# Edge-key comparison rows moved from PE broadcasts in PSUM to a DRAM bounce with broadcast loads into SBUF, with the SP load order and the DVE duplicate-search schedule changed to match

A Trainium2 kernel in raw Bass, reviewed for correctness before it was run.

## The reference

~~~python
import numpy as np
import jax
import jax.numpy as jnp
def _softmax(x, axis=-1):
    return jax.nn.softmax(x, axis=axis)
def _gelu(x):
    return jax.nn.gelu(x, approximate=True)
def _silu(x):
    return jax.nn.silu(x)
def _sigmoid(x):
    return jax.nn.sigmoid(x)
def _layernorm(x, axis=-1, eps=1e-05):
    m = jnp.mean(x, axis=axis, keepdims=True)
    v = jnp.var(x, axis=axis, keepdims=True)
    return (x - m) / jnp.sqrt(v + eps)
def _scatter_add(tgt, idx, src, axis=0):
    return tgt.at[idx].add(src)
def _segment_sum(src, seg, n):
    return jax.ops.segment_sum(src, seg, n)
kernel_name = 'mk_gnn_ffn_d1_gnn_r8_fc57de'
def setup_inputs(seed: int=0):
    np.random.seed(seed)
    _w = jnp.asarray
    def _rec_inputs():
        import jax
        import jax.numpy as jnp
        _gk = jax.random.key(seed)
        x = -0.0005963 + 1.001 * jax.random.normal(jax.random.fold_in(_gk, 1), (384, 1024), jnp.float32)
        _s = jax.random.randint(jax.random.fold_in(_gk, 2), (3072,), 0, 384, jnp.int32)
        _d = jax.random.randint(jax.random.fold_in(_gk, 3), (3072,), 0, 384, jnp.int32)
        _loop = jnp.arange(384, dtype=jnp.int32)
        src = jnp.concatenate([_s, _d, _loop])
        dst = jnp.concatenate([_d, _s, _loop])
        _o = jnp.argsort(dst, stable=True)
        src = src[_o]
        dst = dst[_o]
        edge_type_5 = jax.random.randint(jax.random.fold_in(_gk, 12), (6528,), 0, 5, jnp.int32)
        return (x, src, dst, edge_type_5)
    x, src, dst, edge_type_5 = _rec_inputs()
    def _L0_gnn_setup():
        import jax, jax.numpy as jnp
        import numpy as np
        N = 384
        E = 12288
        IN_F = 1024
        OUT_F = 1024
        H = 16
        D = OUT_F // H
        NUM_ETYPES = 4
        def _build_mask(edge_index, edge_type, edge_type_weights, dtype):
            src, dst = (edge_index[0], edge_index[1])
            w = jax.nn.softplus(edge_type_weights)
            mask = jnp.full((N, N), -jnp.inf, dtype=dtype)
            mask = mask.at[src, dst].set(w[edge_type - 1])
            diag = jnp.diagonal(mask)
            idx = jnp.arange(N)
            mask = mask.at[idx, idx].set(jnp.where(jnp.isneginf(diag), w[3], diag))
            return mask
        key = jax.random.key(seed)
        ks = jax.random.split(key, 20)
        p = lambda k, shape: jax.random.normal(k, shape, dtype=jnp.float32) * 0.02
        return {'x': jax.random.normal(ks[0], (N, IN_F), dtype=jnp.float32), 'edge_index': jax.random.randint(ks[1], (2, E), 0, N), 'edge_type': jax.random.randint(ks[2], (E,), 1, NUM_ETYPES + 1), 'edge_type_weights': jnp.ones((NUM_ETYPES,), jnp.float32) + 0.1 * jax.random.normal(ks[3], (NUM_ETYPES,), dtype=jnp.float32), 'wq': p(ks[4], (OUT_F, IN_F)), 'bq': p(ks[5], (OUT_F,)), 'wk': p(ks[6], (OUT_F, IN_F)), 'bk': p(ks[7], (OUT_F,)), 'wv': p(ks[8], (OUT_F, IN_F)), 'bv': p(ks[9], (OUT_F,)), 'wiq': p(ks[10], (OUT_F, OUT_F)), 'biq': p(ks[11], (OUT_F,)), 'wik': p(ks[12], (OUT_F, OUT_F)), 'bik': p(ks[13], (OUT_F,)), 'wiv': p(ks[14], (OUT_F, OUT_F)), 'biv': p(ks[15], (OUT_F,)), 'wo': p(ks[16], (OUT_F, OUT_F)), 'bo': p(ks[17], (OUT_F,))}
    _L0_gnn_all = _L0_gnn_setup()
    _L0_gnn_in = {k: v for k, v in _L0_gnn_all.items() if k in ('edge_type_weights', 'wq', 'bq', 'wk', 'bk', 'wv', 'bv', 'wiq', 'biq', 'wik', 'bik', 'wiv', 'biv', 'wo', 'bo')}
    del _L0_gnn_all
    def _L0_ffn_setup():
        import jax, jax.numpy as jnp
        import numpy as np
        QMAX = 127.0
        def _ste_round(v):
            return v + jax.lax.stop_gradient(jnp.round(v) - v)
        def _act_fake_quant(x, clip_factor):
            scale = jax.nn.sigmoid(clip_factor) * jnp.max(jnp.abs(x)) / QMAX
            return jnp.clip(_ste_round(x / scale), -QMAX - 1.0, QMAX) * scale
        def _weight_fake_quant(w):
            scale = jnp.max(jnp.abs(w), axis=1, keepdims=True) / QMAX
            return jnp.clip(_ste_round(w / scale), -QMAX - 1.0, QMAX) * scale
        key = jax.random.key(seed)
        k1, k2, k3, k4 = jax.random.split(key, 4)
        B, S, H, I = (8, 1024, 1024, 352)
        return {'x': jax.random.normal(k1, (B, S, H), dtype=jnp.float32), 'clip_x': jnp.full((1,), 4.0, dtype=jnp.float32), 'clip_down': jnp.full((1,), 4.0, dtype=jnp.float32), 'w_gate': jax.random.normal(k2, (I, H), dtype=jnp.float32) * 0.02, 'w_up': jax.random.normal(k3, (I, H), dtype=jnp.float32) * 0.02, 'w_down': jax.random.normal(k4, (H, I), dtype=jnp.float32) * 0.02}
    _L0_ffn_all = _L0_ffn_setup()
    _L0_ffn_in = {k: v for k, v in _L0_ffn_all.items() if k in ('clip_x', 'clip_down', 'w_gate', 'w_up', 'w_down')}
    del _L0_ffn_all
    return {'x': x, 'src': src, 'dst': dst, 'edge_type_5': edge_type_5, 'L0_gnn_edge_type_weights': _L0_gnn_in['edge_type_weights'], 'L0_gnn_wq': _L0_gnn_in['wq'], 'L0_gnn_bq': _L0_gnn_in['bq'], 'L0_gnn_wk': _L0_gnn_in['wk'], 'L0_gnn_bk': _L0_gnn_in['bk'], 'L0_gnn_wv': _L0_gnn_in['wv'], 'L0_gnn_bv': _L0_gnn_in['bv'], 'L0_gnn_wiq': _L0_gnn_in['wiq'], 'L0_gnn_biq': _L0_gnn_in['biq'], 'L0_gnn_wik': _L0_gnn_in['wik'], 'L0_gnn_bik': _L0_gnn_in['bik'], 'L0_gnn_wiv': _L0_gnn_in['wiv'], 'L0_gnn_biv': _L0_gnn_in['biv'], 'L0_gnn_wo': _L0_gnn_in['wo'], 'L0_gnn_bo': _L0_gnn_in['bo'], 'L0_ffn_clip_x': _L0_ffn_in['clip_x'], 'L0_ffn_clip_down': _L0_ffn_in['clip_down'], 'L0_ffn_w_gate': _L0_ffn_in['w_gate'], 'L0_ffn_w_up': _L0_ffn_in['w_up'], 'L0_ffn_w_down': _L0_ffn_in['w_down']}
def reference(x, src, dst, edge_type_5, L0_gnn_edge_type_weights, L0_gnn_wq, L0_gnn_bq, L0_gnn_wk, L0_gnn_bk, L0_gnn_wv, L0_gnn_bv, L0_gnn_wiq, L0_gnn_biq, L0_gnn_wik, L0_gnn_bik, L0_gnn_wiv, L0_gnn_biv, L0_gnn_wo, L0_gnn_bo, L0_ffn_clip_x, L0_ffn_clip_down, L0_ffn_w_gate, L0_ffn_w_up, L0_ffn_w_down):
    import jax
    import jax.numpy as jnp
    def _L0_gnn_ref(x, edge_index, edge_type, edge_type_weights, wq, bq, wk, bk, wv, bv, wiq, biq, wik, bik, wiv, biv, wo, bo):
        import jax, jax.numpy as jnp
        import numpy as np
        N = 384
        E = 12288
        IN_F = 1024
        OUT_F = 1024
        H = 16
        D = OUT_F // H
        NUM_ETYPES = 4
        def _build_mask(edge_index, edge_type, edge_type_weights, dtype):
            src, dst = (edge_index[0], edge_index[1])
            w = jax.nn.softplus(edge_type_weights)
            mask = jnp.full((N, N), -jnp.inf, dtype=dtype)
            mask = mask.at[src, dst].set(w[edge_type - 1])
            diag = jnp.diagonal(mask)
            idx = jnp.arange(N)
            mask = mask.at[idx, idx].set(jnp.where(jnp.isneginf(diag), w[3], diag))
            return mask
        q = x @ wq.T + bq
        k = x @ wk.T + bk
        v = x @ wv.T + bv
        q2 = (q @ wiq.T + biq).reshape(N, H, D).transpose(1, 0, 2)
        k2 = (k @ wik.T + bik).reshape(N, H, D).transpose(1, 0, 2)
        v2 = (v @ wiv.T + biv).reshape(N, H, D).transpose(1, 0, 2)
        mask = _build_mask(edge_index, edge_type, edge_type_weights, x.dtype)
        scale = 1.0 / np.sqrt(D).astype(np.float32)
        scores = jnp.einsum('hnd,hmd->hnm', q2, k2) * scale + mask[None]
        attn = jax.nn.softmax(scores, axis=-1)
        out = jnp.einsum('hnm,hmd->hnd', attn, v2)
        out = out.transpose(1, 0, 2).reshape(N, OUT_F)
        return out @ wo.T + bo
    def _L0_ffn_ref(x, clip_x, clip_down, w_gate, w_up, w_down):
        import jax, jax.numpy as jnp
        import numpy as np
        QMAX = 127.0
        def _ste_round(v):
            return v + jax.lax.stop_gradient(jnp.round(v) - v)
        def _act_fake_quant(x, clip_factor):
            scale = jax.nn.sigmoid(clip_factor) * jnp.max(jnp.abs(x)) / QMAX
            return jnp.clip(_ste_round(x / scale), -QMAX - 1.0, QMAX) * scale
        def _weight_fake_quant(w):
            scale = jnp.max(jnp.abs(w), axis=1, keepdims=True) / QMAX
            return jnp.clip(_ste_round(w / scale), -QMAX - 1.0, QMAX) * scale
        xq = _act_fake_quant(x, clip_x[0])
        gate = jnp.einsum('bsh,ih->bsi', xq, _weight_fake_quant(w_gate))
        up = jnp.einsum('bsh,ih->bsi', xq, _weight_fake_quant(w_up))
        h = _act_fake_quant(jax.nn.silu(gate) * up, clip_down[0])
        return jnp.einsum('bsi,hi->bsh', h, _weight_fake_quant(w_down))
    edge_index = jnp.stack([src, dst])
    x = x + _L0_gnn_ref(_layernorm(x, axis=-1), edge_index, edge_type_5, L0_gnn_edge_type_weights, L0_gnn_wq, L0_gnn_bq, L0_gnn_wk, L0_gnn_bk, L0_gnn_wv, L0_gnn_bv, L0_gnn_wiq, L0_gnn_biq, L0_gnn_wik, L0_gnn_bik, L0_gnn_wiv, L0_gnn_biv, L0_gnn_wo, L0_gnn_bo)
    x = x + _L0_ffn_ref(_layernorm(x, axis=-1)[None], L0_ffn_clip_x, L0_ffn_clip_down, L0_ffn_w_gate, L0_ffn_w_up, L0_ffn_w_down)[0]
    return x
_drawn_inputs = setup_inputs
def setup_inputs(seed=0):
    import zlib
    import numpy as np
    out = dict(_drawn_inputs(seed))
    spreads = {}
    factors = {'L0_gnn_edge_type_weights': 5.653,
     'L0_gnn_wq': 4.047,
     'L0_gnn_bq': 8.0,
     'L0_gnn_wk': 4.03,
     'L0_gnn_bk': 8.0,
     'L0_gnn_bv': 4.995,
     'L0_gnn_wiq': 4.0,
     'L0_gnn_biq': 8.0,
     'L0_gnn_wik': 4.014,
     'L0_gnn_bik': 8.0,
     'L0_gnn_biv': 3.63}
    for name, (base, spread) in spreads.items():
        noise = np.random.default_rng([zlib.crc32(name.encode()), seed]).standard_normal(out[name].shape)
        drawn = base * np.exp(spread * noise) if base else spread * noise
        out[name] = jnp.asarray(drawn.astype(out[name].dtype))
    for name, factor in factors.items():
        out[name] = (out[name] * factor).astype(out[name].dtype)
    return out
~~~

## The kernel before

This version passed the check below.

Parts that the change does not touch are left out, as marked.

~~~python
from contextlib import ExitStack
import concourse.bass as bass
from concourse import mybir
F32 = mybir.dt.float32
F32R = mybir.dt.float32r
BF16 = mybir.dt.bfloat16
F16 = mybir.dt.float16
I32 = mybir.dt.int32
I8 = mybir.dt.int8
ALU = mybir.AluOpType
ACT = mybir.ActivationFunctionType
X_AXIS = mybir.AxisListType.X
AXES = (X_AXIS, mybir.AxisListType.XY)
P = 128
N = 384
NT = N // P
C = 1024
KT = C // P
D = 64
HC = C // 2
E = 6528
EC = 56
GROUPS = 13
LISTS = 3
PER_LIST = E // P // LISTS
I_F = 352
I_TILES = [(0, P), (P, P), (2 * P, I_F - 2 * P)]
IT = len(I_TILES)
RING = 4
STAGE = 4
PIECES = [slice(q * C // 4, (q + 1) * C // 4) for q in range(4)]
CV, CIV, CQ, CK, CPAIR, CO = 0, 8, 16, 24, 32, 48
CHUNKS = 56
BACK = 31
AHEAD = 2
BY_ACT, BY_DVE = (0, 2, 4, 5, 6, 7), (1, 3)
MAGIC = 1.5 * 2.0 ** 23
HALF = 1536.0
HALF_BITS = 0x6600
NO_EDGE = -1e30
LEAST_WEIGHT = 1e-30
QMAX = 127.0
LN_EPS = 1e-5
ROOT_C = 32.0
SCALE = 1.0 / D ** 0.5
BIAS_V, BIAS_Q, BIAS_K, BIAS_IQ, BIAS_IK, BIAS_IV = (KT * i for i in range(6))
def gnn_ffn(nc, x, weights, biases, bias_o, edge_cols, edge_rows, edge_w, clips,
            w_gate_up, w_down, codes, out):
    with ExitStack() as ctx:
        def sb(name, shape, dt):
            return ctx.enter_context(nc.sbuf_tensor(name, shape, dt))
        def sem(name):
            return ctx.enter_context(nc.semaphore(name))
        X = sb("X", [P, NT, C], F32)
        XT = [sb(f"XT{i}", [P, KT, N], F32R) for i in range(2)]
        AT = [sb(f"AT{i}", [P, KT, N], F32R) for i in range(2)]
        QT = [sb(f"QT{i}", [P, KT, N], F32R) for i in range(2)]
# ... lines 58 to 61 left out
        PT = [[sb(f"PT{h}{i}", [P, NT, N], F32R) for i in range(2)] for h in range(2)]
        Q2 = [[sb(f"Q2{b}{i}", [P, N], F32R) for i in range(2)] for b in range(2)]
        K2 = [sb(f"K2{i}", [P, N], F32R) for i in range(2)]
        ROWS = [slice(h * D, h * D + D) for h in range(2)]
        VA = [sb(f"VA{h}", [P, NT, P], F32R) for h in range(2)]
        guT = sb("guT", [P, KT, 2 * I_F], BF16)
        wdN = sb("wdN", [P, KT, I_F], BF16)
        ident = sb("ident", [P, P], F32)
        wide = sb("wide", [P, 5 * P], BF16)
        tri = sb("tri", [P, P], BF16)
        place = sb("place", [P, EC], I32)
        last_stats = sb("last_stats", [P, 3, 6], F32)
        bounds = sb("bounds", [P, 4], F32)
        bias = sb("bias", [P, 6 * KT], F32)
        edges = sb("edges", [P, 3, EC], I32)
        erow = sb("erow", [2 * EC, P], I32)
        rows = sb("rows", [2 * EC, P], F16)
        sel = sb("sel", [2 * EC, EC], F16)
        later = sb("later", [P, 8, P], BF16)
        turner = sb("turner", [P, P], F16)
        minus = sb("minus", [P, 1], F32)
        eps = sb("eps", [P, 1], F32)
        unclip = sb("unclip", [P, 1], F32)
        scaled_inv = sb("scaled_inv", [P, NT], F32)
        fsc = sb("fsc", [P, 3, 2 * 4, 2], F32)
        ecol = sb("ecol", [P, 8, EC], F32)
        dup = sb("dup", [P, EC], F32)
        diag = sb("diag", [P, P], F32)
        ew = sb("ew", [P, 8, 4], F32)
# ... lines 91 to 99 left out
        gmx = sb("gmx", [P, 13], F32)
        nmean = sb("nmean", [P, NT], F32)
        PS = ctx.enter_context(nc.psum_tensor("PS", [P, 8, HC], F32))
        PROJ, TPOSE, OUT = 0, 2, 1
        def score_bank(p, h, m):
            return 2 + h * NT + m if p < 7 else 2 + (2 * m + h) % 4
        def turn_bank(p, h, m):
            return 2 + h * NT + m if p < 7 else 2 + (h * NT + m) % 4
        INNER_V = ((7, 6, 5), (0, 1, 4))
        KEYS = 4
        gu_in = [V2[:, 0:2, HC:C], scratch[:, 0:C].rearrange("p (b c) -> p b c", b=2), V2[:, 0:2, 0:HC]]
        dn_in = [V2[:, 2, HC:HC + I_F], scratch[:, C:C + I_F], V2[:, 2, 0:I_F]]
        gu_half = [a.bitcast(F16).rearrange("p b (c two) -> p b c two", two=2)[:, :, :, 0] for a in gu_in]
        dn_half = [a.bitcast(F16).rearrange("p (c two) -> p c two", two=2)[:, :, 0] for a in dn_in]
        FFN_BUF = (2, 0, 1, 2, 0, 1, 0, 1)
        FFN_LANDED = (32, 32, 32, 48, 64, 64, 96, 80)
        SM = [scratch[:, h * NT * N:(h + 1) * NT * N].rearrange("p (t n) -> p t n", t=NT) for h in range(2)]
        mask = scratch[:, 2 * NT * N:3 * NT * N].rearrange("p (t n) -> p t n", t=NT)
        bo_bc = scratch[:, C + I_F:2 * C + I_F]
# ... lines 119 to 121 left out
        at += IT * N // 2
        units = [area.rearrange("p (k n) -> p k n", k=4)
                 for area in [V2[:, u // 2, u % 2 * HC:(u % 2 + 1) * HC] for u in range(4)]
                 + [stage[:, 1, u * HC:(u + 1) * HC] for u in range(2)]]
        unit_q = [unit[:, 0, :].bitcast(I8).rearrange("p (k n) -> p k n", k=4) for unit in units]
        sig, hid = V2[:, :, 0:N], V2[:, :, HC:HC + N]
        hid_q = [V2[:, i, C - P:C - P + N // 4].bitcast(I8) for i in range(IT)]
        down_t = [sig[:, j, :] for j in range(NT)] + [stage[:, 0:2, :].rearrange("p s c -> p (s c)")[:, j * N:(j + 1) * N]
                                                      for j in range(KT - NT)]
        blank = scratch[:, 3 * C:3 * C + N].rearrange("p (a n) -> p a n", a=1)
        tables = [scratch[:, 0:NT * N], scratch[:, NT * N:2 * NT * N],
                  PT[0][0][:, :, :].rearrange("p t n -> p (t n)").bitcast(F32)]
        mask_flat = scratch[:, 2 * NT * N:3 * NT * N]
        gu_ps = PS[:, 2, :].bitcast(F16).rearrange("p (k i) -> p k i", k=KT)
        DN_BANK = (6, 2, 0)
# ... lines 137 to 139 left out
        WO, GATE, UP, DOWN, RED = ((0, 6), (7, 4), (5, (2, 4))), (2, 5, 1), (0, 7, 3), ((6, 2, 5, 1), (4, 0, 7, 3)), (5, 4)
        TURNED = ((1, 0, 7), (3, 6, 4))
        V_BANK = (7, 6, 0, 1, 0, 1, 0, 1)
        FIRST = (4, 5, 6, 0, 1, 2, 3, 7)
# ... lines 144 to 157 left out
        x_in = [sem(f"x_in{i}") for i in range(NT)]
        edges_in = sem("edges_in")
        small_in = sem("small_in")
        bc_in = sem("bc_in")
        bo_added = sem("bo_added")
        consts = sem("consts")
        dve_chain = sem("dve_chain")
        act_chain = sem("act_chain")
        sums_in = sem("sums_in")
        var_ready = sem("var_ready")
        root_ready = sem("root_ready")
        y_ready = sem("y_ready")
        t_full = sem("t_full")
        t_high = sem("t_high")
        t_low = sem("t_low")
        proj_high = sem("proj_high")
        proj_low = sem("proj_low")
        acc_free = sem("acc_free")
        rows_ready = sem("rows_ready")
        cols_ready = sem("cols_ready")
        blank_ready = sem("blank_ready")
        kind_ready = sem("kind_ready")
        codes_blank = [sem(f"codes_blank{b}") for b in range(LISTS)]
        place_ready = sem("place_ready")
        scattered = [sem(f"scattered{b}") for b in range(LISTS)]
        code_back = [sem(f"code_back{b}") for b in range(LISTS)]
        pool_chain = sem("pool_chain")
        key_full = sem("key_full")
        key_used = sem("key_used")
        ffn_in = [sem(f"ffn_in{i}") for i in range(3)]
        iv_full = sem("iv_full")
        ffn_q = sem("ffn_q")
        ffn_full = sem("ffn_full")
        ffn_evac = sem("ffn_evac")
        down_packed = sem("down_packed")
        down_full = sem("down_full")
        down_ready = sem("down_ready")
# ... lines 195 to 233 left out
        class Chain:
            def __init__(self, eng, s):
                self.eng, self.sem, self.n = eng, s, 0
            def link(self, ins):
                ins.then_inc(self.sem, 1)
                self.n = self.n + 1
            def join(self):
                self.eng.wait_ge(self.sem, self.n)
            def step(self, ins):
                self.link(ins)
                self.join()
        block = ctx.enter_context(nc.Block())
        @block.sync
        def _(sp):
            def load(c, slot):
                sp.dma_start(stage[:, slot, :], weights[bass.ds(c, 1), :, :].rearrange("c p n -> p (c n)")
                             ).then_inc(stage_in[slot], 16)
            def load_ffn(s, taken):
                if taken:
                    sp.wait_ge(ffn_evac, taken)
                i, j = s // 4, s % 4
                buf = FFN_BUF[s]
                if j < IT:
                    sp.dma_start(gu_in[buf], w_gate_up[IT * i + j:IT * i + j + 1, :, :].rearrange(
                        "s p (b n) -> p (s b) n", b=2)).then_inc(ffn_in[buf], 16)
                sp.dma_start(dn_in[buf], w_down[s:s + 1, :, :].rearrange("s p n -> p (s n)")
                             ).then_inc(ffn_in[buf], 16)
            for t in range(NT):
                sp.dma_start(X[:, t, :], x[t * P:(t + 1) * P, :]).then_inc(x_in[t], 16)
            for c in range(STAGE):
                load(c, c)
            sp.wait_ge(blank_ready, 1)
            for b in range(LISTS):
                sp.dma_start(codes[b].rearrange("(m p n) -> p m n", m=NT, p=P), blank.to_broadcast([P, NT, N])
                             ).then_inc(codes_blank[b], 16)
            def chunks(first, last):
                with sp.Fori(first // STAGE, last // STAGE) as i:
                    for j in range(STAGE):
                        sp.wait_ge(w_low, STAGE * i + (j - STAGE + 1))
                        load(STAGE * i + j, j)
            def next_chunk(c):
                sp.wait_ge(w_low, c - STAGE + 1)
                load(c, c % STAGE)
            sp.wait_ge(t_full, KT)
            load_ffn(0, 0)
            load_ffn(1, 0)
            next_chunk(4)
            load_ffn(2, 0)
            next_chunk(5)
            for c in range(6, 10):
                next_chunk(c)
            for c in range(10, 13):
                next_chunk(c)
            load_ffn(3, 1)
            next_chunk(13)
            load_ffn(4, 2)
            load_ffn(5, 3)
            next_chunk(14)
            next_chunk(15)
            load_ffn(6, 4)
            next_chunk(16)
            load_ffn(7, 5)
            for c in range(17, 20):
                next_chunk(c)
            chunks(20, CHUNKS)
            for q in range(KT // 2):
                cs = slice(2 * q * P, 2 * (q + 1) * P)
                sp.wait_ge(y_out, 2 * q + 2)
                sp.dma_start(out.rearrange("(m p) c -> p m c", p=P)[:, :, cs], X[:, :, cs]).then_inc(out_done, 16)
            sp.wait_ge(out_done, 16 * (KT // 2))
        @block.gpsimd
        def _(pool):
            pool.memset(ident[:, :], 0.0).then_inc(consts, 1)
            pool.memset(wide[:, :], 0.0).then_inc(consts, 1)
            pool.memset(tri[:, :], 1.0).then_inc(consts, 1)
            pool.memset(minus[:, :], -HALF).then_inc(consts, 1)
            for w in range(4):
                ins = pool.memset(kinds[:, w:w + 1], float(w))
            ins.then_inc(consts, 1)
            pool.wait_ge(consts, 5)
            pool.affine_select(out=ident[:, :], in_=ident[:, :], compare_op=ALU.not_equal, fill=1.0,
                               base=0, pattern=[[-1, P]], channel_multiplier=1).then_inc(consts, 1)
            pool.affine_select(out=wide[:, 2 * P:3 * P], in_=wide[:, 2 * P:3 * P], compare_op=ALU.not_equal,
                               fill=1.0, base=0, pattern=[[-1, P]], channel_multiplier=1).then_inc(consts, 1)
            pool.affine_select(out=tri[:, :], in_=tri[:, :], compare_op=ALU.is_ge,
                               fill=0.0, base=-1, pattern=[[1, P]], channel_multiplier=-1).then_inc(consts, 1)
            pool.memset(gmx[:, 4:4 + IT], 0.0)
            pool.memset(eps[:, :], 0.25 * LN_EPS)
            pool.memset(fsc[:, :, :, :], 1.0)
            pool.memset(turner[:, :], 0.0).then_inc(consts, 1)
            pool.memset(sel[:, :], 0.0).then_inc(consts, 1)
            pool.wait_ge(consts, 10)
            pool.affine_select(out=turner[:, :], in_=turner[:, :], compare_op=ALU.not_equal, fill=1.0,
                               base=0, pattern=[[-1, P]], channel_multiplier=1).then_inc(consts, 1)
            pool.memset(blank, 0.0).then_inc(blank_ready, 1)
            chain = Chain(pool, pool_chain)
            chain.step(pool.affine_select(out=sel[:, :], in_=sel[:, :], compare_op=ALU.not_equal, fill=float(N),
                                          base=0, pattern=[[-1, EC]], channel_multiplier=1))
            pool.affine_select(out=sel[:, :], in_=sel[:, :], compare_op=ALU.not_equal, fill=1.0,
                               base=-EC, pattern=[[-1, EC]], channel_multiplier=1).then_inc(rows_ready, 1)
            SRC, DST, KEY, TYP, NEG, VAL, SPARE = range(7)
            pool.wait_ge(edges_in, 2 * 16)
            pool.tensor_copy(rows[:, :], erow[:, :]).then_inc(rows_ready, 1)
            chain.link(pool.tensor_copy(ecol[:, SRC, :], edges[:, 0, :]))
            chain.link(pool.tensor_copy(ecol[:, DST, :], edges[:, 1, :]))
            chain.step(pool.tensor_scalar(ecol[:, TYP, :], edges[:, 2, :], 4.0, -1.0, ALU.min, ALU.add))
            chain.link(pool.tensor_scalar(ecol[:, KEY, :], ecol[:, SRC, :], float(N), None, ALU.mult))
            chain.step(pool.tensor_scalar(ecol[:, NEG, :], ecol[:, TYP, :], 0.0, 4.0, ALU.is_lt, ALU.mult))
            chain.link(pool.tensor_tensor(ecol[:, KEY, :], ecol[:, KEY, :], ecol[:, DST, :], ALU.add))
            chain.step(pool.tensor_tensor(ecol[:, TYP, :], ecol[:, TYP, :], ecol[:, NEG, :], ALU.add))
            pool.sem_inc(cols_ready, 1)
            def edge_values():
                parts = (VAL, NEG, SPARE, SPARE + 1)
                pool.wait_ge(kind_ready, 1)
                for w, to in enumerate(parts):
                    chain.link(pool.tensor_scalar(ecol[:, to, :], ecol[:, TYP, :], float(w), ew[:, 5, w:w + 1],
                                                  ALU.is_equal, ALU.mult))
                chain.join()
                chain.link(pool.tensor_tensor(ecol[:, VAL, :], ecol[:, VAL, :], ecol[:, NEG, :], ALU.add))
                chain.step(pool.tensor_tensor(ecol[:, SPARE, :], ecol[:, SPARE, :], ecol[:, SPARE + 1, :], ALU.add))
                chain.step(pool.tensor_tensor(ecol[:, VAL, :], ecol[:, VAL, :], ecol[:, SPARE, :], ALU.add))
            def low(c, slot):
                pool.wait_ge(w_high, c + 1)
# ... lines 357 to 366 left out
            for i in range(PER_LIST):
                for b in range(LISTS):
# ... lines 369 to 371 left out
                    else:
                        pool.wait_ge(codes_blank[b], 16)
                    pool.indirect_dma_start(codes[b].rearrange("(n a) -> n a", a=1),
                                            bass.IndirectOffsetOnAxis(ap=place[:, t:t + 1], axis=0),
# ... lines 376 to 380 left out
            for b in range(LISTS):
                pool.wait_ge(scattered[b], 16 * PER_LIST)
                pool.dma_start(tables[b].rearrange("p (m n) -> p m n", m=NT),
                               codes[b].rearrange("(m p n) -> p m n", m=NT, p=P)).then_inc(code_back[b], 16)
            pool.wait_ge(w_low, BACK)
            for c in range(BACK, CPAIR + 4):
# ... lines 387 to 409 left out
            low(51, 3)
            spare_low(52)
            pair_v(7)
            for c in range(53, CHUNKS):
                spare_low(c)
        @block.scalar
        def _(act):
            chain = Chain(act, act_chain)
            act.dma_start(edges[:, :, :], edge_cols).then_inc(edges_in, 16)
            act.dma_start(erow[:, :], edge_rows).then_inc(edges_in, 16)
            act.dma_start(bias[:, :], biases).then_inc(small_in, 16)
            act.dma_start(ew[:, 0, :], edge_w.rearrange("(a n) -> a n", a=1).to_broadcast([P, 4])
                          ).then_inc(small_in, 16)
            act.dma_start(clip[:, 0, :], clips.rearrange("(a n) -> a n", a=1).to_broadcast([P, 2])
                          ).then_inc(small_in, 16)
            act.wait_ge(consts, 11)
            chain.step(act.activation(rs[:, 6, :], kinds[:, 0:NT], ACT.Sqrt))
            def high(c2, c, slot):
                act.wait_ge(stage_in[slot % STAGE], 16 * (c2 + 1))
                act.wait_ge(w_used, c + 1)
                act.activation(ring[0][:, slot, :], stage[:, slot % STAGE, :], ACT.Copy).then_inc(w_high, 1)
            def spare_high(c):
                act.wait_ge(stage_in[c % STAGE], 16 * (c // STAGE + 1))
                act.wait_ge(w_used, RING + (CO if c == CHUNKS - 1 else CO - 1))
                act.activation(wo_chunk(c - CO)[0], stage[:, c % STAGE, :], ACT.Copy).then_inc(w_high, 1)
# ... lines 435 to 441 left out
            act.wait_ge(x_in[1], 16)
            chain.step(act.activation(V2[:, 1, :], X[:, 1, :], ACT.Identity, accum_out=sums[:, 0:1]))
            chain.step(act.activation(sums[:, 1:2], sums[:, 0:1], ACT.Copy, scale=-1.0 / (ROOT_C * C)))
            act.activation(V2[:, 1, :], X[:, 1, :], ACT.Square, scale=1.0 / ROOT_C, bias=sums[:, 1:2],
                           accum_out=sums[:, 2:3]).then_inc(sums_in, 1)
# ... lines 447 to 450 left out
            for c in range(AHEAD):
                high(0, c, c)
            act.dma_start(bo_bc, bias_o.rearrange("(a n) -> a n", a=1).to_broadcast([P, C])).then_inc(bc_in, 16)
            for n, k in enumerate(FIRST):
                act.wait_ge(t_full, min(n + 2, KT))
# ... lines 456 to 614 left out
                               scale=gmx[0:iw, 12:13]).then_inc(ht_ready, 1)
            down_take(2)
            act.wait_ge(dsc_ready, 1)
            for j in BY_ACT:
                act.wait_ge(d_full, j + 1)
                act.activation(down_t[j], PS[:, DOWN[0][j % 4], 0:N], ACT.Copy, scale=dsc[:, j:j + 1]).then_inc(d_scaled, 1)
        @block.tensor
        def _(pe):
            pe.sem_inc(w_used, RING)
            pe.wait_ge(consts, 11)
            def keep_clock(n, columns=slice(0, N), bank=0):
                for _ in range(n):
                    pe.matmul(PS[:, bank, columns], wide[:, 0:P], wide[:, 0:columns.stop - columns.start],
                              start=True, stop=True)
            spare_columns = slice(N, HC)
            keep_clock(40, spare_columns, 7)
            for m in range(NT):
                pe.wait_ge(y_ready, m + 1)
                for k in FIRST[-1:] + FIRST[:-1]:
# ... lines 634 to 640 left out
            def passes(outs, lhs, rhs, start, stop):
                for n, (a, b) in enumerate(((0, 0), (0, 1), (1, 0))):
                    ins = pe.matmul(outs, lhs[a], rhs[b], start=start and n == 0, stop=stop and n == 2,
                                    skip_group_check=True)
                return ins
            def begin(c, a):
                pe.wait_ge(w_low, c + 1)
                if a is not None:
                    pe.wait_ge(proj_low, a + 1)
            def part(slot, bank, src, ks):
# ... lines 651 to 663 left out
                n = IT * (s // 4) + s % 4
                pe.wait_ge(ffn_q, s + 1)
                if n:
                    pe.wait_ge(ffn_evac, n)
                buf, iw = FFN_BUF[s], I_TILES[s % 4][1]
                for k in range(KT):
                    ins = pe.transpose(gu_ps[:, k, 0:iw], gu_half[buf][0:iw, k // 4, k % 4 * P:(k % 4 + 1) * P],
                                       turner[0:iw, 0:iw])
                ins.then_inc(ffn_full, 1)
            def keys(g):
                if g > 1:
                    pe.wait_ge(key_used, g - 1)
                for n in range(4):
                    e = 4 * g + n
                    ins = pe.matmul(PS[:, KEYS + g % 2, n * P:(n + 1) * P],
                                    sel[:, e:e + 1].to_broadcast([2 * EC, P]), rows[:, :], start=True, stop=True,
                                    skip_group_check=True)
                ins.then_inc(key_full, 1)
            def low_last(s):
                w = [ring[i][:, s, :].rearrange("p (k o) -> p k o", k=KT) for i in range(2)]
                outs = PS[:, V_BANK[s], 0:N]
                pe.wait_ge(w_high, s + 1)
                def rest(n):
                    k = FIRST[n]
                    if s == 0:
                        pe.wait_ge(t_low, 2 + n + 1)
                    pe.matmul(outs, w[0][:, k, :], XT[1][:, k, :], start=False, stop=False, skip_group_check=True)
                def low_weight(n):
                    k = FIRST[n]
                    return pe.matmul(outs, w[1][:, k, :], XT[0][:, k, :], start=False, stop=n == KT - 1,
                                     skip_group_check=True)
                for n, k in enumerate(FIRST):
                    if s == 0:
                        pe.wait_ge(t_high, n + 1)
                    pe.matmul(outs, w[0][:, k, :], XT[0][:, k, :], start=n == 0, stop=False, skip_group_check=True)
                    if n:
                        rest(n - 1)
                    if s == 0 and n >= 4:
                        if n == 4:
                            pe.wait_ge(w_low, 1)
# ... lines 704 to 706 left out
                for n in range(4 if s == 0 else 0, KT):
                    ins = low_weight(n)
                return ins
            for s in range(8):
                if s < 2:
                    finish(low_last(s))
                else:
                    begin(s, s)
                    finish(part(s % RING, V_BANK[s], XT, range(KT)))
                if s == 0:
                    pe.wait_ge(rows_ready, 2)
                for g in (2 * s, 2 * s + 1):
                    if g < 13:
                        keys(g)
                if s > 5:
                    ffn_turn(s - 6)
            for c in range(8):
                i, j = c // 4, c % 4
                pe.wait_ge(w_low, CIV + c + 1)
                if i == 0:
                    pe.wait_ge(proj_low, 2 * j + 4)
                w = [ring[s][:, c % RING, :].rearrange("p (k o) -> p k o", k=2) for s in range(2)]
                for m in range(NT):
                    if c == 0 and m == 2:
                        pe.wait_ge(key_used, 13)
                    if c == 4 and m == 0:
                        pe.wait_ge(proj_low, 8 + 2)
                    for k2 in range(2):
                        k = 2 * j + k2
                        ins = passes(PS[:, INNER_V[i][m], :], [AT[s][:, k, m * P:(m + 1) * P] for s in range(2)],
                                     [w[s][:, k2, :] for s in range(2)], k == 0, k == KT - 1)
                    if j == 3 and m < NT - 1:
                        ins.then_inc(iv_full, 1)
                finish(ins)
# ... lines 741 to 970 left out
        def _(dve):
# ... lines 972 to 1031 left out
            SRC, DST, KEY, TYP, NEG, VAL = range(6)
            def tile_low(a, k, b, dst, col):
                dve.wait_ge(proj_high, a + 1)
                at_k = [dst[s][:, bass.ds(k, 1), :].rearrange("p k n -> p (k n)") for s in range(2)]
                dve.scalar_tensor_tensor(at_k[1], PS[:, PROJ + b, 0:N], bias[:, bass.ds(col, 1)],
                                         at_k[0].bitcast(F32), ALU.add, ALU.subtract).then_inc(proj_low, 1)
            dve.wait_ge(small_in, 3 * 16)
            def once(g):
                if g > 1:
                    dve.wait_ge(key_used, g - 1)
                dve.wait_ge(key_full, g + 1)
                for n in range(4):
                    e = 4 * g + n
                    ins = dve.scalar_tensor_tensor(later[:, g % 2 * 4 + n, :], PS[:, KEYS + g % 2, n * P:(n + 1) * P],
                                                   ecol[:, KEY, e:e + 1], tri[:, :], ALU.is_equal, ALU.mult,
                                                   accum_out=dup[:, e:e + 1])
                ins.then_inc(key_used, 1)
            def ffn_step(s):
                buf, j = FFN_BUF[s], s % 4
                dve.wait_ge(ffn_in[buf], FFN_LANDED[s])
                if j < IT:
                    chain.link(dve.tensor_reduce(fsc[:, 0, s, 0:1], gu_in[buf], AXES[1], ALU.max,
                                                 apply_absolute_value=True))
                chain.step(dve.tensor_reduce(fsc[:, 0, s, 1:2], dn_in[buf], AXES[0], ALU.max,
                                             apply_absolute_value=True))
                both = slice(0 if j < IT else 1, 2)
                chain.step(dve.tensor_scalar(fsc[:, 1, s, both], fsc[:, 0, s, both], 1.0 / QMAX, None, ALU.mult))
                chain.step(dve.reciprocal(fsc[:, 2, s, both], fsc[:, 1, s, both]))
                if j < IT:
                    dve.tensor_scalar(gu_in[buf], gu_in[buf], fsc[:, 2, s, 0:1], MAGIC + HALF_BITS, ALU.mult, ALU.add)
                dve.tensor_scalar(dn_in[buf], dn_in[buf], fsc[:, 2, s, 1:2], MAGIC + HALF_BITS, ALU.mult, ALU.add
                                  ).then_inc(ffn_q, 1)
            dve.wait_ge(consts, 11)
            dve.wait_ge(cols_ready, 1)
            def low(c):
                dve.wait_ge(w_high, c + 1)
                dve.tensor_tensor(ring[1][:, c % RING, :], stage[:, c % STAGE, :], ring[0][:, c % RING, :].bitcast(F32),
                                  ALU.subtract).then_inc(w_low, 1)
            def kind_weights():
                dve.wait_ge(soft_in, 1)
                chain.step(dve.scalar_tensor_tensor(ew[:, 4, :], ew[:, 0, :], 0.0, ew[:, 3, :], ALU.max, ALU.add))
                dve.tensor_scalar(ew[:, 5, :], ew[:, 4, :], 1.0 / SCALE, LEAST_WEIGHT, ALU.mult, ALU.max
                                  ).then_inc(kind_ready, 1)
            for s in range(8):
                tile_low(s, s, V_BANK[s], AT, BIAS_V + s)
                for g in (2 * s, 2 * s + 1):
                    if g < GROUPS:
                        once(g)
                if s == 6:
                    dve.wait_ge(key_used, GROUPS)
                    used = slice(0, LISTS * PER_LIST)
                    dve.scalar_tensor_tensor(place[:, used], dup[:, used], 2.0 ** 20, ecol[:, KEY, used], ALU.mult, ALU.add
                                             ).then_inc(place_ready, 1)
                if s == 5:
                    kind_weights()
                if s in (2, 4, 6):
                    ffn_step(s // 2 - 1)
            dve.wait_ge(w_low, CIV + 2)
# ... lines 1090 to 1095 left out
            for s in range(8):
                low(CQ + 2 + s)
                if s < 2 * NT:
                    m, cs = s // 2, slice(s % 2 * HC, (s % 2 + 1) * HC)
                    dve.tensor_tensor(X[:, m, cs], X[:, m, cs], bo_bc[:, cs], ALU.add).then_inc(bo_added, 1)
                tile_low(s + 8, s, s % 2, QT, s + BIAS_Q)
            dve.wait_ge(soft_in, 2)
            chain.step(dve.tensor_scalar(clip[:, 2, :], clip[:, 1, :], 1.0, None, ALU.add))
            chain.step(dve.tensor_scalar(unclip[:, :], clip[:, 2, 0:1], QMAX, None, ALU.mult))
            chain.step(dve.reciprocal(clip[:, 3, :], clip[:, 2, :]))
# ... lines 1106 to 1110 left out
            def edge_base():
                for b in range(LISTS):
                    dve.wait_ge(codes_blank[b], 16)
                dve.wait_ge(kind_ready, 1)
                chain.link(dve.tensor_scalar(diag[:, :], ident[:, :], 0.0, NO_EDGE, ALU.is_equal, ALU.mult))
# ... lines 1116 to 1133 left out
            def q_low(t):
                dve.wait_ge(proj_high, 2 * t + 25)
                dve.scalar_tensor_tensor(Q2[t % 2][1][:, :], PS[:, PROJ, 0:N], bias[:, BIAS_IQ + t:BIAS_IQ + t + 1],
                                         Q2[t % 2][0][:, :].bitcast(F32), ALU.add, ALU.subtract).then_inc(proj_low, 1)
            def k_low(t):
                dve.wait_ge(proj_high, 2 * t + 26)
                dve.scalar_tensor_tensor(K2[1][:, :], PS[:, PROJ + (t < 2), 0:N], bias[:, BIAS_IK + t:BIAS_IK + t + 1],
                                         K2[0][:, :].bitcast(F32), ALU.add, ALU.subtract).then_inc(proj_low, 1)
            def masked(p, h, tiles):
                for m in tiles:
# ... lines 1144 to 1210 left out
            for m in range(NT):
# ... lines 1212 to 1219 left out
                for n, cs, acc in parts:
# ... lines 1221 to 1225 left out
                    dve.tensor_tensor_reduce(X[:, m, cs], acc, X[:, m, cs], 1.0, -3e38,
                                             ALU.add, ALU.max, to).then_inc(x_added, 1)
                    dve.wait_ge(x_added, t + 1)
                    chain.link(dve.bn_stats(last_stats[:, n, :] if m == NT - 1 else stats[:, m, n, :], X[:, m, cs]))
# ... lines 1230 to 1238 left out
                if m < NT - 1:
                    dve.tensor_scalar(nmean[:, m:m + 1], mean, -1.0, None, ALU.mult).then_inc(mean_ready, 1)
                root_first(mv[:, m, 1:2], m)
                t = 2 * m
# ... lines 1243 to 1261 left out
                else:
                    dve.tensor_tensor(gmx[:, m:m + 1], over[:, m:m + 1], inv, ALU.mult).then_inc(red_t, 1)
                dve.tensor_scalar(scaled_inv[:, m:m + 1], inv, unclip[:, 0:1], None, ALU.mult).then_inc(inv_ready, 1)
            def last_y(hf):
                cs = slice(hf * HC, (hf + 1) * HC)
# ... lines 1267 to 1301 left out
            greatest(1).then_inc(h_scale, 1)
            dve.tensor_scalar(dsc[:, :], fsc[:, 1, :, 1], gmx[:, 10:11], None, ALU.mult).then_inc(dsc_ready, 1)
            dve.wait_ge(h_scale, 1)
            chain.step(dve.tensor_scalar(hid_q[0], hid[:, 0, :], gmx[:, 12:13], None, ALU.mult))
# ... lines 1306 to 1314 left out
            for j in range(KT):
                cs = slice(j * P, (j + 1) * P)
                dve.wait_ge(back_full, j + 1)
                dve.tensor_tensor(X[:, :, cs], PS[:, DOWN[1][j % 4], 0:N].rearrange("p (m n) -> p m n", m=NT), X[:, :, cs],
                                  ALU.add).then_inc(y_out, 1)
NAMES = ["x", "weights", "biases", "bias_o", "edge_cols", "edge_rows", "edge_w", "clips",
         "w_gate_up", "w_down"]
def layout(x, src, dst, edge_type_5, L0_gnn_edge_type_weights, L0_gnn_wq, L0_gnn_bq, L0_gnn_wk, L0_gnn_bk,
# ... lines 1323 to 1334 left out
    ones = np.ones((IT * P - I_F, C), np.float32)
    edge = [np.concatenate([np.asarray(a, np.int32), np.full(EC * P - E, f, np.int32)]).reshape(EC, P)
            for a, f in ((src, -1), (dst, -1), (edge_type_5, 1))]
    return {
        "x": np.asarray(x), "weights": weights, "biases": np.ascontiguousarray(biases),
        "bias_o": np.asarray(L0_gnn_bo),
        "edge_cols": np.ascontiguousarray(np.stack(edge).transpose(2, 0, 1)),
        "edge_rows": np.concatenate(edge[:2]),
        "edge_w": np.asarray(L0_gnn_edge_type_weights),
        "clips": np.concatenate([np.asarray(L0_ffn_clip_x), np.asarray(L0_ffn_clip_down)]),
        "w_gate_up": np.concatenate([np.asarray(L0_ffn_w_gate), ones, np.asarray(L0_ffn_w_up), ones]
                                    ).reshape(2 * IT, P, C),
        "w_down": np.asarray(L0_ffn_w_down).reshape(KT, P, I_F),
    }
def kernel(**inputs):
    import numpy as np
    import concourse.bacc as bacc
    from concourse.bass_utils import run_bass_kernel_spmd
    nc = bacc.Bacc("TRN2", target_bir_lowering=False, num_devices=1, dynamic_dma_scratch_size=8192)
    arrays = {f"in_{k}": np.ascontiguousarray(v) for k, v in layout(**inputs).items()}
    args = [nc.dram_tensor(f"in_{n}", arrays[f"in_{n}"].shape, mybir.dt.from_np(arrays[f"in_{n}"].dtype),
                           kind="ExternalInput").ap() for n in NAMES]
    out = nc.dram_tensor("out", (N, C), F32, kind="ExternalOutput").ap()
    codes = [nc.dram_tensor(f"codes{b}", (N * N,), F32, kind="Internal").ap() for b in range(LISTS)]
    gnn_ffn(nc, *args, codes, out)
    result = run_bass_kernel_spmd(nc, [arrays], core_ids=[0])
    return result.results[0]["out"]
~~~

## The change

The duplicate-edge search needs every row of 128 edge keys replicated on all partitions. The earlier version built these rows with selector matmuls into two PSUM banks. This version has the Pool engine compute the key `src * N + dst` once per edge in row layout and write it to a DRAM buffer, and SP then loads it back with a broadcast access pattern into parts of QT and PT that are still idle. That takes 13 groups of matmuls and a bank hand-over off the PE, while DVE does the same comparisons one projection tile later.

~~~diff
--- before.py
+++ after.py
@@ -44,9 +44,9 @@
 ROOT_C = 32.0
 SCALE = 1.0 / D ** 0.5
 BIAS_V, BIAS_Q, BIAS_K, BIAS_IQ, BIAS_IK, BIAS_IV = (KT * i for i in range(6))
 def gnn_ffn(nc, x, weights, biases, bias_o, edge_cols, edge_rows, edge_w, clips,
-            w_gate_up, w_down, codes, out):
+            w_gate_up, w_down, codes, key_rows, out):
     with ExitStack() as ctx:
         def sb(name, shape, dt):
             return ctx.enter_context(nc.sbuf_tensor(name, shape, dt))
         def sem(name):
@@ -73,11 +73,10 @@
         last_stats = sb("last_stats", [P, 3, 6], F32)
         bounds = sb("bounds", [P, 4], F32)
         bias = sb("bias", [P, 6 * KT], F32)
         edges = sb("edges", [P, 3, EC], I32)
-        erow = sb("erow", [2 * EC, P], I32)
-        rows = sb("rows", [2 * EC, P], F16)
-        sel = sb("sel", [2 * EC, EC], F16)
+        erow = sb("erow", [EC, 2, P], I32)
+        rows = sb("rows", [EC, 2, P], F32)
         later = sb("later", [P, 8, P], BF16)
         turner = sb("turner", [P, P], F16)
         minus = sb("minus", [P, 1], F32)
         eps = sb("eps", [P, 1], F32)
@@ -105,9 +104,12 @@
             return 2 + h * NT + m if p < 7 else 2 + (2 * m + h) % 4
         def turn_bank(p, h, m):
             return 2 + h * NT + m if p < 7 else 2 + (h * NT + m) % 4
         INNER_V = ((7, 6, 5), (0, 1, 4))
-        KEYS = 4
+        KEY_PART = 3
+        key_area = [QT[0], QT[0], QT[1], QT[1], PT[0][1]]
+        key_cols = [area[:, :, :].rearrange("p k n -> p (k n)").bitcast(F32)[:, at_c:at_c + n * 4 * P]
+                    for area, at_c, n in zip(key_area, (0, 12 * P, 0, 12 * P, 0), (3, 3, 3, 3, 1))]
         gu_in = [V2[:, 0:2, HC:C], scratch[:, 0:C].rearrange("p (b c) -> p b c", b=2), V2[:, 0:2, 0:HC]]
         dn_in = [V2[:, 2, HC:HC + I_F], scratch[:, C:C + I_F], V2[:, 2, 0:I_F]]
         gu_half = [a.bitcast(F16).rearrange("p b (c two) -> p b c two", two=2)[:, :, :, 0] for a in gu_in]
         dn_half = [a.bitcast(F16).rearrange("p (c two) -> p c two", two=2)[:, :, 0] for a in dn_in]
@@ -172,18 +174,18 @@
         t_low = sem("t_low")
         proj_high = sem("proj_high")
         proj_low = sem("proj_low")
         acc_free = sem("acc_free")
-        rows_ready = sem("rows_ready")
+        rows_out = sem("rows_out")
+        key_in = [sem(f"key_in{q}") for q in range(5)]
         cols_ready = sem("cols_ready")
         blank_ready = sem("blank_ready")
         kind_ready = sem("kind_ready")
         codes_blank = [sem(f"codes_blank{b}") for b in range(LISTS)]
         place_ready = sem("place_ready")
         scattered = [sem(f"scattered{b}") for b in range(LISTS)]
         code_back = [sem(f"code_back{b}") for b in range(LISTS)]
         pool_chain = sem("pool_chain")
-        key_full = sem("key_full")
         key_used = sem("key_used")
         ffn_in = [sem(f"ffn_in{i}") for i in range(3)]
         iv_full = sem("iv_full")
         ffn_q = sem("ffn_q")
@@ -261,27 +263,41 @@
             for t in range(NT):
                 sp.dma_start(X[:, t, :], x[t * P:(t + 1) * P, :]).then_inc(x_in[t], 16)
             for c in range(STAGE):
                 load(c, c)
-            sp.wait_ge(blank_ready, 1)
-            for b in range(LISTS):
-                sp.dma_start(codes[b].rearrange("(m p n) -> p m n", m=NT, p=P), blank.to_broadcast([P, NT, N])
-                             ).then_inc(codes_blank[b], 16)
+            def load_keys(q):
+                sp.wait_ge(rows_out, 16)
+                at_q, n = q * KEY_PART * 4 * P, key_cols[q].shape[1]
+                sp.dma_start(key_cols[q], key_rows[at_q:at_q + n].rearrange("(a n) -> a n", a=1).to_broadcast([P, n])
+                             ).then_inc(key_in[q], 16)
+            def fill_tables():
+                sp.wait_ge(blank_ready, 1)
+                for b in range(LISTS):
+                    sp.dma_start(codes[b].rearrange("(m p n) -> p m n", m=NT, p=P), blank.to_broadcast([P, NT, N])
+                                 ).then_inc(codes_blank[b], 16)
             def chunks(first, last):
                 with sp.Fori(first // STAGE, last // STAGE) as i:
                     for j in range(STAGE):
                         sp.wait_ge(w_low, STAGE * i + (j - STAGE + 1))
                         load(STAGE * i + j, j)
             def next_chunk(c):
                 sp.wait_ge(w_low, c - STAGE + 1)
                 load(c, c % STAGE)
+            load_keys(0)
             sp.wait_ge(t_full, KT)
             load_ffn(0, 0)
+            next_chunk(4)
+            load_keys(1)
+            next_chunk(5)
+            load_keys(2)
             load_ffn(1, 0)
-            next_chunk(4)
+            next_chunk(6)
+            load_keys(3)
+            load_keys(4)
+            next_chunk(7)
             load_ffn(2, 0)
-            next_chunk(5)
-            for c in range(6, 10):
+            fill_tables()
+            for c in range(8, 10):
                 next_chunk(c)
             for c in range(10, 13):
                 next_chunk(c)
             load_ffn(3, 1)
@@ -320,21 +336,19 @@
             pool.memset(gmx[:, 4:4 + IT], 0.0)
             pool.memset(eps[:, :], 0.25 * LN_EPS)
             pool.memset(fsc[:, :, :, :], 1.0)
             pool.memset(turner[:, :], 0.0).then_inc(consts, 1)
-            pool.memset(sel[:, :], 0.0).then_inc(consts, 1)
-            pool.wait_ge(consts, 10)
+            pool.wait_ge(consts, 9)
             pool.affine_select(out=turner[:, :], in_=turner[:, :], compare_op=ALU.not_equal, fill=1.0,
                                base=0, pattern=[[-1, P]], channel_multiplier=1).then_inc(consts, 1)
             pool.memset(blank, 0.0).then_inc(blank_ready, 1)
             chain = Chain(pool, pool_chain)
-            chain.step(pool.affine_select(out=sel[:, :], in_=sel[:, :], compare_op=ALU.not_equal, fill=float(N),
-                                          base=0, pattern=[[-1, EC]], channel_multiplier=1))
-            pool.affine_select(out=sel[:, :], in_=sel[:, :], compare_op=ALU.not_equal, fill=1.0,
-                               base=-EC, pattern=[[-1, EC]], channel_multiplier=1).then_inc(rows_ready, 1)
             SRC, DST, KEY, TYP, NEG, VAL, SPARE = range(7)
             pool.wait_ge(edges_in, 2 * 16)
-            pool.tensor_copy(rows[:, :], erow[:, :]).then_inc(rows_ready, 1)
+            chain.link(pool.tensor_scalar(rows[:, 0, :], erow[:, 0, :], float(N), None, ALU.mult))
+            chain.step(pool.tensor_copy(rows[:, 1, :], erow[:, 1, :]))
+            chain.step(pool.tensor_tensor(rows[:, 0, :], rows[:, 0, :], rows[:, 1, :], ALU.add))
+            pool.dma_start(key_rows.rearrange("(e p) -> e p", e=EC), rows[:, 0, :]).then_inc(rows_out, 16)
             chain.link(pool.tensor_copy(ecol[:, SRC, :], edges[:, 0, :]))
             chain.link(pool.tensor_copy(ecol[:, DST, :], edges[:, 1, :]))
             chain.step(pool.tensor_scalar(ecol[:, TYP, :], edges[:, 2, :], 4.0, -1.0, ALU.min, ALU.add))
             chain.link(pool.tensor_scalar(ecol[:, KEY, :], ecol[:, SRC, :], float(N), None, ALU.mult))
@@ -415,15 +429,15 @@
         @block.scalar
         def _(act):
             chain = Chain(act, act_chain)
             act.dma_start(edges[:, :, :], edge_cols).then_inc(edges_in, 16)
-            act.dma_start(erow[:, :], edge_rows).then_inc(edges_in, 16)
+            act.dma_start(erow[:, :, :], edge_rows.rearrange("(h e) p -> e h p", h=2)).then_inc(edges_in, 16)
             act.dma_start(bias[:, :], biases).then_inc(small_in, 16)
             act.dma_start(ew[:, 0, :], edge_w.rearrange("(a n) -> a n", a=1).to_broadcast([P, 4])
                           ).then_inc(small_in, 16)
             act.dma_start(clip[:, 0, :], clips.rearrange("(a n) -> a n", a=1).to_broadcast([P, 2])
                           ).then_inc(small_in, 16)
-            act.wait_ge(consts, 11)
+            act.wait_ge(consts, 10)
             chain.step(act.activation(rs[:, 6, :], kinds[:, 0:NT], ACT.Sqrt))
             def high(c2, c, slot):
                 act.wait_ge(stage_in[slot % STAGE], 16 * (c2 + 1))
                 act.wait_ge(w_used, c + 1)
@@ -620,9 +634,9 @@
                 act.activation(down_t[j], PS[:, DOWN[0][j % 4], 0:N], ACT.Copy, scale=dsc[:, j:j + 1]).then_inc(d_scaled, 1)
         @block.tensor
         def _(pe):
             pe.sem_inc(w_used, RING)
-            pe.wait_ge(consts, 11)
+            pe.wait_ge(consts, 10)
             def keep_clock(n, columns=slice(0, N), bank=0):
                 for _ in range(n):
                     pe.matmul(PS[:, bank, columns], wide[:, 0:P], wide[:, 0:columns.stop - columns.start],
                               start=True, stop=True)
@@ -669,17 +683,8 @@
                 for k in range(KT):
                     ins = pe.transpose(gu_ps[:, k, 0:iw], gu_half[buf][0:iw, k // 4, k % 4 * P:(k % 4 + 1) * P],
                                        turner[0:iw, 0:iw])
                 ins.then_inc(ffn_full, 1)
-            def keys(g):
-                if g > 1:
-                    pe.wait_ge(key_used, g - 1)
-                for n in range(4):
-                    e = 4 * g + n
-                    ins = pe.matmul(PS[:, KEYS + g % 2, n * P:(n + 1) * P],
-                                    sel[:, e:e + 1].to_broadcast([2 * EC, P]), rows[:, :], start=True, stop=True,
-                                    skip_group_check=True)
-                ins.then_inc(key_full, 1)
             def low_last(s):
                 w = [ring[i][:, s, :].rearrange("p (k o) -> p k o", k=KT) for i in range(2)]
                 outs = PS[:, V_BANK[s], 0:N]
                 pe.wait_ge(w_high, s + 1)
@@ -712,13 +717,8 @@
                     finish(low_last(s))
                 else:
                     begin(s, s)
                     finish(part(s % RING, V_BANK[s], XT, range(KT)))
-                if s == 0:
-                    pe.wait_ge(rows_ready, 2)
-                for g in (2 * s, 2 * s + 1):
-                    if g < 13:
-                        keys(g)
                 if s > 5:
                     ffn_turn(s - 6)
             for c in range(8):
                 i, j = c // 4, c % 4
@@ -726,10 +726,8 @@
                 if i == 0:
                     pe.wait_ge(proj_low, 2 * j + 4)
                 w = [ring[s][:, c % RING, :].rearrange("p (k o) -> p k o", k=2) for s in range(2)]
                 for m in range(NT):
-                    if c == 0 and m == 2:
-                        pe.wait_ge(key_used, 13)
                     if c == 4 and m == 0:
                         pe.wait_ge(proj_low, 8 + 2)
                     for k2 in range(2):
                         k = 2 * j + k2
@@ -1038,12 +1036,14 @@
             dve.wait_ge(small_in, 3 * 16)
             def once(g):
                 if g > 1:
                     dve.wait_ge(key_used, g - 1)
-                dve.wait_ge(key_full, g + 1)
+                q = g // KEY_PART
+                dve.wait_ge(key_in[q], 16)
                 for n in range(4):
                     e = 4 * g + n
-                    ins = dve.scalar_tensor_tensor(later[:, g % 2 * 4 + n, :], PS[:, KEYS + g % 2, n * P:(n + 1) * P],
+                    at_e = (e - q * KEY_PART * 4) * P
+                    ins = dve.scalar_tensor_tensor(later[:, g % 2 * 4 + n, :], key_cols[q][:, at_e:at_e + P],
                                                    ecol[:, KEY, e:e + 1], tri[:, :], ALU.is_equal, ALU.mult,
                                                    accum_out=dup[:, e:e + 1])
                 ins.then_inc(key_used, 1)
             def ffn_step(s):
@@ -1060,9 +1060,9 @@
                 if j < IT:
                     dve.tensor_scalar(gu_in[buf], gu_in[buf], fsc[:, 2, s, 0:1], MAGIC + HALF_BITS, ALU.mult, ALU.add)
                 dve.tensor_scalar(dn_in[buf], dn_in[buf], fsc[:, 2, s, 1:2], MAGIC + HALF_BITS, ALU.mult, ALU.add
                                   ).then_inc(ffn_q, 1)
-            dve.wait_ge(consts, 11)
+            dve.wait_ge(consts, 10)
             dve.wait_ge(cols_ready, 1)
             def low(c):
                 dve.wait_ge(w_high, c + 1)
                 dve.tensor_tensor(ring[1][:, c % RING, :], stage[:, c % STAGE, :], ring[0][:, c % RING, :].bitcast(F32),
@@ -1073,12 +1073,12 @@
                 dve.tensor_scalar(ew[:, 5, :], ew[:, 4, :], 1.0 / SCALE, LEAST_WEIGHT, ALU.mult, ALU.max
                                   ).then_inc(kind_ready, 1)
             for s in range(8):
                 tile_low(s, s, V_BANK[s], AT, BIAS_V + s)
-                for g in (2 * s, 2 * s + 1):
-                    if g < GROUPS:
+                for g in (2 * s - 2, 2 * s - 1):
+                    if 0 <= g < GROUPS:
                         once(g)
-                if s == 6:
+                if s == 7:
                     dve.wait_ge(key_used, GROUPS)
                     used = slice(0, LISTS * PER_LIST)
                     dve.scalar_tensor_tensor(place[:, used], dup[:, used], 2.0 ** 20, ecol[:, KEY, used], ALU.mult, ALU.add
                                              ).then_inc(place_ready, 1)
@@ -1355,7 +1355,8 @@
     args = [nc.dram_tensor(f"in_{n}", arrays[f"in_{n}"].shape, mybir.dt.from_np(arrays[f"in_{n}"].dtype),
                            kind="ExternalInput").ap() for n in NAMES]
     out = nc.dram_tensor("out", (N, C), F32, kind="ExternalOutput").ap()
     codes = [nc.dram_tensor(f"codes{b}", (N * N,), F32, kind="Internal").ap() for b in range(LISTS)]
-    gnn_ffn(nc, *args, codes, out)
+    key_rows = nc.dram_tensor("key_rows", (EC * P,), F32, kind="Internal").ap()
+    gnn_ffn(nc, *args, codes, key_rows, out)
     result = run_bass_kernel_spmd(nc, [arrays], core_ids=[0])
     return result.results[0]["out"]
~~~

## The check

The check is the build for the chip, then a run in the instruction-level simulator with its race detector on. The run must end, and the outputs must be finite and agree with the reference within bounds. The ways it can end:

A. it passes
B. a data race: two accesses to the same memory (SBUF, PSUM or DRAM) that nothing orders, a PSUM bank conflict among them
C. a semaphore race: a wait that different increments can meet, or an increment or clear that is not ordered with a wait and can change what the wait sees
D. deadlock or hang: instructions wait on each other for ever, whether the build finds the cycle, the simulator stops, or the run times out
E. NaN or inf turns up in an output or on the way
F. wrong values: finite, but they differ from the reference by more than the check allows
G. a read of memory that was never written or still holds another tile's data, or an access out of bounds
H. the build refuses the kernel: no space, an operand or instruction that the hardware rules do not allow, or a check of the builder such as low-precision accumulation
I. the chip stops the program with an error

## The review, before the run

**Key areas in QT and PT.** `key_cols` covers `QT[0]` columns 0–1535 and 1536–3071, the same halves of `QT[1]`, and 512 columns of `PT[0][1]`. QT holds 8·384 = 3072 columns and PT 1152, so all five pieces fit. SP writes them and DVE reads them after `dve.wait_ge(key_in[q], 16)`, with one semaphore per piece.

The next writers are the Q projections. DVE writes `QT[1]` later, after its `dve.wait_ge(key_used, GROUPS)`. The other half, `QT[0]`, is written after a PE accumulation.
- PE passes `pe.wait_ge(proj_low, 8 + 2)` before any Q tile.
- The waits `2 * j + 4` for AT columns 2j and 2j+1 show that `proj_low` carries an offset of 2, so 10 means `tile_low(7)`.
- By then DVE has issued `once(0)` to `once(11)`, which are all the reads of QT.
- `once(12)` comes after `tile_low(7)`, but it reads only `PT[0][1]`, which is first needed in attention.

**DRAM bounce.** Both writes into `rows` are joined by `chain.step` before the add, and the add is joined before the DMA. `load_keys` waits `rows_out` ≥ 16. The last piece ends at 6144 + 512 = 6656, inside 7168 elements.

**Layout and numerics.** `"(h e) p -> e h p"` puts the src and dst of row e on partition e, so `key_rows[e*128+p]` matches `ecol[p, KEY, e]`. Keys stay below 2^24, so fp32 equality is exact. Padding gives -385 on both sides. Group 12 has q = 4 and `at_e` from 0 to 384.

**Schedule.** The pair `(2 * s - 2, 2 * s - 1)` for s = 1..7, bounded by 13, visits groups 0–12 once each. `place` moves to s = 7, after `wait_ge(key_used, GROUPS)`. The two-deep `later` buffer keeps its `key_used` guard.

**Deadlock.** DVE now depends on SP, and SP depends on `w_low`.
- `load_keys(0)` needs only Pool's DMA.
- Pieces 1, 2 and 3–4 follow chunks 4, 5 and 6, which need `w_low` of 1, 2 and 3.
- `load_ffn(2, 0)` and `fill_tables` follow chunk 7, which needs 4.
- The first four chunks have ring slots from `pe.sem_inc(w_used, RING)`, and any DVE work that these waits need comes before `once(0)` in DVE order, so none of them comes back to the duplicate search.

The later `place_ready` would hang only if Pool waited for it before producing residue 7. That Pool code is not shown. `dve.wait_ge(w_low, CIV + 2)` before DVE's own residues indicates that Pool completes ten first. Chunk 9 needs PE tile 6, not tile 7.

**Counts of `consts`.** Five memsets, three selects, the turner memset and the turner select make 10. Pool waits 9 before the turner select; ACT, PE and DVE wait 10.

**PSUM banks 4 and 5.** Only the key matmuls needed the removed `key_used` wait on PE. The old `keys(0)` and `keys(1)` wrote these banks straight after V tile 0, so their earlier readers were already ordered at that point. Inner V therefore finds them free.

**Blank tables.** `blank` sits in scratch columns 3072–3455, inside `mask`. It is now read later, but `edge_base` still waits every `codes_blank[b]`, and so does the first scatter of each list.

**Builder rules.** A DMA into an F32R tensor viewed as F32 has a precedent in `tables[2]`. The comparison now has two SBUF tensor inputs, both starting at partition 0, so the hazard in the Trainium skill's "VectorE: DVE Perf Modes" page for inputs in different quadrants does not arise.

**Least trusted place: SBUF space.** `erow` and `rows` grow to 1024 bytes each and `sel` goes, a net 1168 bytes per partition. The Trainium skill's "SBUF — State Buffer" page gives 224 KiB active, and the build reserves 8192, leaving 221184. The shown tensors plus inferred sizes for V2, stage, ring and a 3456-column scratch give about 219.4 KB after the change, before the hidden small tensors and padding. That appears to fit, with perhaps 1 KB to spare.

Chances: A 84%, B 4%, C 1%, D 4%, E 0.5%, F 1.5%, G 1%, H 3.5%, I 0.5%.

Forecast: A

## The result

The version passed the check. It also gave the right result on a Trainium2 chip.

## Which parts matter

Each of these was run through the same check:

- the change without its part at lines 419 to 624 (from `act.dma_start(erow[:, :], edge_rows).then_inc(edges_in, 16)`) of the kernel before: deadlocked ("DeadlockException: Deadlock detected! / simulate(): machine quiescent with 53 timeline(s) still parked — deadlock: /   core 0 I-1417: parked on DeviceAcquire { device: Engine { engine: PE, component: WAIT_STAGE }, role: OTHER, parts: DeviceParts { mask: 65535, mode: 0 } }")

## Why

The pass rests on four places where the new path replaces an old ordering. One of them was tested by leaving part of the change out.

**The count on `consts`.** Pool still issues five counted memsets and three counted selects, then `pool.memset(turner[:, :], 0.0).then_inc(consts, 1)`. The memset of `sel` is gone. That makes 9, which matches `pool.wait_ge(consts, 9)`, and the turner select makes 10. Nothing in the code shown raises `consts` afterwards.

ACT, PE and DVE all wait for 10. Without the part covering the ACT and PE hunks, those two engines still carry `act.wait_ge(consts, 11)` and `pe.wait_ge(consts, 11)`. In code order PE's wait comes second on its queue, right after `pe.sem_inc(w_used, RING)`. ACT's comes after its opening DMAs. Pool's last increment of `consts` does not wait on either of them, and it stops at 10.

That run deadlocked, and the instruction named in the message is parked trying to acquire PE's wait stage. The count explains this, although the message does not tie I-1417 to a source line.

**The trip through DRAM.** Pool writes both halves of `rows`, a product and a copy, joins them, adds them and joins again. Only then does it issue the DMA to `key_rows` with `then_inc(rows_out, 16)`. SP reads only after `sp.wait_ge(rows_out, 16)`, and DVE compares only after `dve.wait_ge(key_in[q], 16)`. Each piece has its own semaphore. Without the `rows_out` wait, nothing would order the DRAM write before the broadcast read (not run).

**Borrowed space.**
- The pieces take columns 0–1535 and 1536–3071 of both QT tensors, each 3072 wide. The last 512 go into `PT[0][1]`, which has 1152.
- `once(0)` to `once(11)` read QT, and all of them precede or fall in trip s = 6.
- `tile_low(7)` comes after them in DVE order. PE waits `proj_low, 8 + 2` before the second half of inner V, ahead of the Q tiles.
- QT[1] is later overwritten by DVE itself through `tile_low(s + 8, s, s % 2, QT, s + BIAS_Q)`.
- `once(12)` runs in s = 7 after `tile_low(7)`, so it is not covered by that PE wait. It takes its key rows from `PT[0][1]`, not from QT.

Had the last piece also been placed in QT, that PE wait would not have covered its reads (not run).

**The shifted search.** The pair `(2 * s - 2, 2 * s - 1)`, limited by `0 <= g < GROUPS`, gives groups 0 and 1 at s = 1 and so on to 10 and 11 at s = 6. Group 12 falls at s = 7, so `key_used` reaches 13 only there. The place computation moved to `if s == 7:` for this reason. Left at s = 6, DVE would wait for 13 with only 12 of its own increments issued, and no other engine is shown raising `key_used`. It would stop for ever (not run).

**Values.** The largest key is 383·384 + 383 = 147455, exact in fp32. Padding gives -385 in both layouts. The access `"(h e) p -> e h p"` places both ends of one edge on one partition. With the old plain row order, partition e would receive rows 2e and 2e+1 of `edge_rows`, mixing unrelated rows.

**What is not settled.** The run with a part left out removed the `erow` layout and both `consts` waits together. It stopped on a deadlock, so it says nothing about the layout. No run removed the `rows_out` wait, the place move or the new SP order. The margin in SBUF is known only to be enough.

## On a chip

The Trainium skill's "DMA: Bandwidth & Descriptors" page says that on silicon only the full completion semaphore orders a DMA that reads what an earlier one wrote. The code waits for the full 16 at both steps of the bounce, and the version also gave the right result on a Trainium2 chip. That result shows values only, and nothing shown tells whether the change made the kernel faster.

## The review in hindsight

The forecast was right. The step that decided it was to count rather than compare by eye: "Five memsets, three selects, the turner memset and the turner select make 10", set against the waits on all four engines. The run with a part left out shows that this count is load-bearing.

The check that `once(12)` takes its key rows from `PT[0][1]` and not from QT also mattered, because that group falls after the `proj_low` increment that protects QT.

The place named as least trusted, SBUF space, rested partly on inferred sizes, and the build accepted it. The review noted the move of `place` to s = 7 but did not say that leaving it at s = 6 would have made DVE wait on its own thirteenth increment.

## What to carry to other kernels

When an instruction that raises a shared semaphore is removed, recount every increment and correct every wait on it, on every engine: here two stale waits for 11 against a total of 10 deadlocked the run. When data is moved by a DMA out and a DMA back in, make the second wait for the first one's full completion count, since the DMA skill page says that a shared queue or engine does not order them.
